# A change to a kernel

A Trainium2 kernel in raw Bass. Each change is traced through the code before it is run; then its result is given, and at the end why.

## The inputs

From the reference program:

~~~python
kernel_name = 'mk_seq_postln_d1_jaxref_r4_8a79c0'
~~~

The reference program's inputs, by name, type and shape:

~~~text
L0_attn_hidden_states: float32 [8, 1024, 256]
L0_attn_w_in: float32 [1024, 256]
L0_attn_w_conv: float32 [512, 1, 4]
L0_attn_w_xproj: float32 [96, 512]
L0_attn_w_dt: float32 [512, 64]
L0_attn_b_dt: float32 [512]
L0_attn_A_log: float32 [512, 16]
L0_attn_D: float32 [512]
L0_attn_w_out: float32 [256, 512]
L0_ffn_W_qkv: float32 [256, 768]
L0_ffn_b_qkv: float32 [768]
L0_ffn_W_gate: float32 [256, 8]
L0_ffn_b_gate: float32 [8]
L0_ffn_W_experts: float32 [8, 256, 256]
L0_ffn_b_experts: float32 [8, 256]
~~~

## The kernel

This version passes the check below. Parts that the changes do not touch are left out, as marked.

~~~python
from contextlib import ExitStack
import concourse.bass as bass
from concourse import mybir
F32 = mybir.dt.float32
BF16 = mybir.dt.bfloat16
F32R = mybir.dt.float32r
F16 = mybir.dt.float16
ALU = mybir.AluOpType
ACT = mybir.ActivationFunctionType
AX = mybir.AxisListType
P = 128
NB = 8
T = 1024
TT = T // P
H = 256
KH = H // P
DIN = 512
M = DIN // P
NS = 16
R = 64
KC = 4
PAD = KC - 1
HALF = 512
HEADS = 16
HD = H // HEADS
E = 8
QR = 3 * HD
# ... lines 28 to 33 left out
SEQ = (0, 2, 1, 3)
# ... lines 35 to 37 left out
Q_UP = 2.0 ** 15
XD = R + 2 * NS
QD = 64
# ... lines 41 to 46 left out
TB = 64
# ... lines 48 to 51 left out
VC = 32
EPS = 1e-5
# ... lines 54 to 67 left out
def mamba_phase(nc, d):
    with ExitStack() as ctx:
        def sb(name, shape, dt=F32):
            return ctx.enter_context(nc.sbuf_tensor(name, shape, dt))
        def sem(name):
            return ctx.enter_context(nc.semaphore(name))
        ps = ctx.enter_context(nc.psum_tensor("ps1", [P, 8, HALF], F32))
# ... lines 75 to 83 left out
        ident = sb("ident1", [P, P])
# ... lines 85 to 87 left out
        eps_col = sb("eps_col1", [P, 1])
# ... lines 89 to 111 left out
        s_const = sem("constants_ready1")
# ... lines 113 to 141 left out
        s_cr = tuple(sem(f"c_rep_loaded{g}") for g in range(CR))
        s_rep = tuple(sem(f"delta_rep_loaded{j}") for j in range(2 * QN))
# ... lines 144 to 152 left out
        s_o = sem("out_proj_done")
# ... lines 154 to 169 left out
        def _(sp):
# ... lines 171 to 177 left out
            def load_rep(b, m):
                sp.wait_ge(s_dl, b * M + (m + 1))
                sp.sem_inc(s_dls, 1)
# ... lines 181 to 185 left out
            def load_c(b, first, last):
                for n in range(first, last):
                    g = n % NG
                    sp.wait_ge(s_zc, b * U + (n * QN + CZ - (CR - 1) * QN))
                    if n == first:
                        sp.sem_inc(s_free_c, 1)
                    for q in range(QS):
                        sp.dma_start(c_rep[q * QD:(q + 1) * QD, n % CR, :],
                                     d["c"][ds(b, 1), g * QS + q, :].broadcast_to([QD, T])).then_inc(s_cr[n % CR], 16)
# ... lines 195 to 203 left out
            def units(b, more):
# ... lines 205 to 207 left out
                if more:
                    sp.wait_ge(s_o, (b + 1) * 4)
# ... lines 210 to 230 left out
            for r in range(2):
                sp.dma_start(eye[r * TB:(r + 1) * TB, :], d["ident"][0:TB, 0:TB]).then_inc(s_w, 16)
            sp.dma_start(ident[:, :], d["ident"]).then_inc(s_w, 16)
# ... lines 234 to 236 left out
            sp.wait_ge(s_const, 3)
# ... lines 238 to 250 left out
        def _(pool):
            pool.sem_inc(s_zc, CZ)
            pool.memset(one_col[:, :], 1.0).then_inc(s_const, 1)
            pool.memset(eps_col[:, :], EPS).then_inc(s_const, 1)
            pool.wait_ge(s_const, 2)
            pool.memset(w_dt[R:XD, :], 0.0).then_inc(s_const, 1)
            pool.wait_ge(s_const, 3)
            pool.memset(x_dbl[XD:XD + 1, :], 1.0).then_inc(s_const, 1)
            pool.wait_ge(s_const, 4)
            pool.memset(s_res[:, :, :], 0.0).then_inc(s_const, 1)
            pool.wait_ge(s_w, WEIGHTS)
            for m in range(M):
                pool.tensor_scalar(d_diag[:, m, :], ident[:, :], d_col[:, m:m + 1], None, ALU.mult).then_inc(s_const, 1)
            def conv(c):
# ... lines 265 to 268 left out
                for j in range(KC):
                    tap = tap_t if j else hs[:, m, :]
                    weight = w_conv[:, m, PAD - j:PAD - j + 1].broadcast_to([P, T - j])
                    mult = pool.tensor_tensor(tap[:, 0:T - j], h_raw[:, 0:T - j], weight, ALU.mult)
                    if j:
                        mult.then_inc(s_cvp, 1)
                        pool.wait_ge(s_cvp, at + (2 * j - 1))
                        pool.tensor_tensor(hs[:, m, j:T], hs[:, m, j:T], tap[:, 0:T - j], ALU.add).then_inc(s_cvp if j < KC - 1 else s_cvpd, 1)
# ... lines 277 to 289 left out
            with pool.Fori(0, NB - 1) as b:
# ... lines 291 to 294 left out
        def _(pe):
            pe.sem_inc(s_y, ZR // QN)
            pe.sem_inc(s_dbx, 1)
            def in_proj(col, bank, half, then):
                w, col = (w_hs, col) if col < M else (w_res, col - M)
                for k in range(KH):
                    mm = pe.matmul(ps[:, bank + half, :], w[:, k, col * P:(col + 1) * P],
                                   xT[:, k, half * HALF:(half + 1) * HALF], start=(k == 0), stop=(k == KH - 1))
                if half == 1:
                    mm.then_inc(then, 1)
            def dt_proj(m, to):
                for half in range(2):
                    mm = pe.matmul(ps[:, 2 * to + half, :], w_dt[:, m * P:(m + 1) * P],
                                   x_dbl[:, half * HALF:(half + 1) * HALF], start=True, stop=True)
                mm.then_inc(s_dt, 1)
            def turn_u(b, m, to):
                pe.wait_ge(s_u, b * M + (m + 1))
                for i in range(NI):
                    for r in range(2):
                        t = r * HALF + i * TB
                        mm = pe.matmul(ps[r * TB:(r + 1) * TB, 2 * to + i // 4, (i % 4) * P:(i % 4 + 1) * P], sp_w[:, t:t + TB],
                                       ident[:, :], start=True, stop=True)
                mm.then_inc(s_tr, 1)
            def dbx(b, k):
# ... lines 319 to 324 left out
                pe.sem_inc(s_free, 1)
                for i in range(NI):
                    for q in range(QS):
                        for r in range(2):
                            rows = slice(r * TB, (r + 1) * TB)
                            mm = pe.matmul(ps[q * QD:(q + 1) * QD, 2 + 2 * (k % 2) + r, i * TB:(i + 1) * TB],
                                           u_t[rows, i, m * P + j * QD:m * P + (j + 1) * QD],
                                           diag[rows, i, g * QS + q, :], start=True, stop=True)
                mm.then_inc(s_dbx, 1)
            def d_times_hs(m):
                for half in range(2):
                    pe.matmul(ps[:, half, :], d_diag[:, m, :], hs[:, m, half * HALF:(half + 1) * HALF],
                              start=True, stop=False, skip_group_check=True)
            def add(b, grp):
# ... lines 339 to 343 left out
                for half in range(2):
                    for j in range(QN):
                        mm = pe.matmul(ps[j * QD:(j + 1) * QD, half, :], eye[:, :],
                                       z[:, (grp * QN + j) % ZR, half * HALF:(half + 1) * HALF],
                                       start=False, stop=(g == NG - 1), skip_group_check=True)
                mm.then_inc(s_y, 1)
            def out_proj(b, t):
# ... lines 351 to 354 left out
                for m in range(M):
                    mm = pe.matmul(ps[:, 6 + a % 2, (t % 2) * H:(t % 2 + 1) * H],
                                   yg[:, m, t * P:(t + 1) * P], w_out[:, m, :], start=(m == 0), stop=(m == M - 1))
                if t % 2:
                    mm.then_inc(s_o, 1)
# ... lines 360 to 364 left out
            def prologue(c):
# ... lines 366 to 378 left out
                for n, m in enumerate(X_ORDER):
                    pe.wait_ge(s_hs, c * M + (n + 1))
                    for half in range(2):
                        mm = pe.matmul(ps[0:XD, 6 + half, :], w_xp[:, m, :], hs[:, m, half * HALF:(half + 1) * HALF],
                                       start=(n == 0), stop=(n == M - 1))
                mm.then_inc(s_xp, 1)
# ... lines 385 to 387 left out
                for i in range(NI):
                    for r in range(2):
                        t = r * HALF + i * TB
                        mm = pe.matmul(ps[r * TB:(r + 1) * TB, 4, i * NS:(i + 1) * NS], x_dbl[rows, t:t + TB],
                                       ident[rows, rows], start=True, stop=True)
                mm.then_inc(s_bt, 1)
# ... lines 394 to 441 left out
            with pe.Fori(0, NB - 1) as b:
# ... lines 443 to 452 left out
        def _(act):
# ... lines 454 to 459 left out
            act.sem_inc(s_da, AR)
            act.wait_ge(s_const, CONSTS)
            act.wait_ge(s_a, QS * M)
            act.activation(a_rep[:, :, :, :], a_rep[:, :, :, :], ACT.Copy, scale=-1.0).then_inc(s_a, 1)
# ... lines 464 to 477 left out
            def take_u(b, m):
                act.wait_ge(s_tr, b * M + (m + 1))
                act.activation(u_t[:, :, m * P:(m + 1) * P], pair(Y if m == 0 else XP).rearrange("p (i c) -> p i c", c=P),
                               ACT.Copy).then_inc(s_ut, 1)
# ... lines 482 to 491 left out
            def inv_std(b):
                act.wait_ge(s_ve, b + 1)
                act.activation(rstd[:, :], ln[:, 1, :], ACT.Ln, bias=eps_col[:, :]).then_inc(s_lv, 1)
                act.wait_ge(s_lv, b + 1)
                act.activation(rstd[:, :], rstd[:, :], ACT.Exp, scale=-0.5).then_inc(s_rs, 1)
            def ln_out(b, first, last):
# ... lines 498 to 500 left out
                for t in range(first, last):
                    act.wait_ge(s_xc, b * TT + (t + 1))
                    act.activation(x_nat[:, t, :], x_nat[:, t, :], ACT.Copy, scale=rstd[:, t:t + 1]).then_inc(s_x1, 1)
            def prologue(c):
                act.wait_ge(s_ih, c * M + 2)
                act.activation(h_raw, pair(IN), ACT.Copy).then_inc(s_he, 1)
# ... lines 507 to 510 left out
                act.activation(x_dbl[0:XD, :], pair(XP)[0:XD, :], ACT.Copy).then_inc(s_xd, 1)
# ... lines 512 to 547 left out
            with act.Fori(0, NB - 1) as b:
# ... lines 549 to 554 left out
        def _(dve):
            dve.sem_inc(s_z, SZ)
            dve.sem_inc(s_yg, 1)
            dve.wait_ge(s_w, WEIGHTS)
            dve.wait_ge(s_const, CONSTS)
            def conv(c, n):
# ... lines 561 to 564 left out
                for back in range(1, KC):
                    dve.wait_ge(s_cv, c * ((M - 1) * (KC - 1)) + (n * (KC - 1) + back))
                    dve.scalar_tensor_tensor(out=hs[:, m, back:T], in0=src[:, 0:T - back], scalar=w_conv[:, m, PAD - back:PAD - back + 1],
                                             in1=hs[:, m, back:T], op0=ALU.mult, op1=ALU.add)\
                       .then_inc(s_cv if back < KC - 1 else s_cvd, 1)
            def softplus(b, m):
                at = b * M + m
                to = delta[:, :]
# ... lines 573 to 575 left out
                dve.scalar_tensor_tensor(out=to, in0=pair(IN if m == 0 else XP), scalar=0.0, in1=to,
                                         op0=ALU.max, op1=ALU.add).then_inc(s_spc, 1)
                dve.wait_ge(s_spc, at * 2 + 2)
                dve.tensor_tensor(to, to, sp_e[:, :], ALU.subtract).then_inc(s_dl, 1)
                dve.wait_ge(s_dl, at + 1)
                dve.tensor_tensor(sp_w[:, :], to, hs[:, m, :], ALU.mult).then_inc(s_u, 1)
            def residual(b, a):
                dve.wait_ge(s_xn, (b + 1) * 16)
                dve.wait_ge(s_o, b * 4 + (a + 1))
                to = x_nat[:, 2 * a:2 * a + 2, :].rearrange("p t h -> p (t h)")
                dve.tensor_tensor(to, to, ps[:, 6 + a % 2, :], ALU.add).then_inc(s_r, 1)
# ... lines 587 to 597 left out
            def make_diag(c, part):
# ... lines 599 to 603 left out
                dve.tensor_tensor(diag[:, :, first:last, :],
                                  eye[:, :].unsqueeze(1).unsqueeze(1).broadcast_to([P, NI, 4, TB]),
                                  b_t[:, :, first:last].unsqueeze(3).broadcast_to([P, NI, 4, TB]), ALU.mult).then_inc(s_dg, 1)
# ... lines 607 to 639 left out
            with dve.Fori(0, NB - 1) as b:
# ... lines 641 to 648 left out
def attention_phase(nc, d):
    with ExitStack() as ctx:
        def sb(name, shape, dt=F32):
            return ctx.enter_context(nc.sbuf_tensor(name, shape, dt))
        def sem(name):
            return ctx.enter_context(nc.semaphore(name))
        ps = ctx.enter_context(nc.psum_tensor("ps2", [P, 8, HALF], F32))
        def pair(i):
            return ps[:, 2 * i:2 * i + 2, :].rearrange("p a b -> p (a b)")
        GV = H + E
        QUARTERS = P // VC
        w_qk = sb("w_qk", [P, 2, KH, 2 * H], F16)
        w_vg = sb("w_vg", [P, 2, KH, GV], F16)
        w_e = sb("w_e", [P, 2, KH, E * H], F16)
# ... lines 663 to 665 left out
        ident = sb("ident2", [P, P])
        low = sb("low", [P, E, E])
        eps_col = sb("eps_col2", [P, 1])
        x_in = sb("x_in", [P, TT, H])
        acc = sb("acc", [P, TT, H])
        x1T = sb("x1T", [P, 2, KH, T], F16)
        qk_parts = sb("qk_parts", [P, 2, 2, T], F16)
        q_st = sb("q_st", [P, HEADS, T], F16)
        k_st = sb("k_st", [P, HEADS, T], F16)
        v_all = sb("v_all", [P, TT, H])
        v_h = sb("v_h", [P, TT, VC])
# ... lines 677 to 682 left out
        m_hi = sb("m_hi", [P, TT], F16)
        m_parts = sb("m_parts", [P, 2, TT])
        m_rows = sb("m_rows", [2 * TT, P], F16)
        ones = sb("ones2", [P, P])
        tiny = sb("tiny", [P, 1])
        sq_e = sb("sq_e", [P, KH * E, H])
        diag_b = sb("diag_b", [P, 2 * KH, P])
# ... lines 690 to 696 stand in the diff
        sum_w = sb("sum_w", [P, KH, 2 + E])
        r_w = sb("r_w", [P, 2, 2 + E])
        probs = sb("probs", [P, TT, T])
        g_cmp = probs[:, 0, :].rearrange("p (s t e f) -> p s t e f", s=2, t=TT, e=E)
        combT = probs[0:E, 1, :]
        scaled = probs[:, 2, :].rearrange("p (s e n) -> p s e n", s=2, e=2)
        raw_e = probs[:, 0:4, :].rearrange("p t n -> p (t n)").rearrange("p (k n) -> p k n", k=KH)
# ... lines 704 to 710 stand in the diff
        stats = sb("stats2", [P, TT, 6])
        ln = sb("ln2", [P, 3, TT])
        rstd = sb("rstd2", [P, TT])
# ... lines 714 to 716 left out
        s_const = sem("constants_ready2")
# ... lines 718 to 760 left out
        s_mt = sem("max_transposed")
        s_mr = sem("max_rows_ready")
# ... lines 763 to 767 left out
        s_o = sem("o_taken")
        s_ot = sem("o_transposed")
        s_rc = sem("row_sum_inverted")
        s_nm = sem("head_normalised")
# ... lines 772 to 777 left out
        s_y = sem("out_tile_done")
        s_done = sem("out_stored")
        WEIGHTS = 16 * 5
# ... lines 781 to 791 stand in the diff
                sp.dma_start(x_in[:, :, :], d["x1"][ds(b + 1, 1)].rearrange("o (t p) h -> p (o t) h", p=P)).then_inc(s_x, 16)
            load_x(0)
            sp.dma_start(ident[:, :], d["ident"]).then_inc(s_wq, 16)
# ... lines 795 to 798 left out
            for dst, src in ((b_e, d["b_e"]), (b_vg, d["b_vg"].broadcast_to([P, GV]))):
                sp.dma_start(dst[:, :], src).then_inc(s_w, 16)
            sp.dma_start(low[:, :, :], d["low"]).then_inc(s_w, 16)
            sp.sem_inc(s_done, 16)
            sp.sem_inc(s_md, 16)
            sp.sem_inc(s_qst[0], 16)
            sp.sem_inc(s_qst[1], 16)
            def store_parts(b, pair_of):
# ... lines 807 to 811 left out
                for i in range(KH):
                    sp.wait_ge(s_qst[i], b * (16 * KH) + (16 * pair_of + 32))
                    sp.sem_inc(s_mark, 1)
            def load_stacks(b, c):
                for j in range(3):
                    for g in range(2):
                        for stack, part, first in ((q_st, QPART[j], 0), (k_st, KPART[j], H)):
                            row = first + c * HC * HD
                            sp.dma_start(stack[g * RG + j * HD:g * RG + (j + 1) * HD, c * HC:(c + 1) * HC, :],
                                         d["qk"][part, row:row + HC * HD, :].rearrange("(h r) t -> r h t", r=HD)
                                         ).then_inc(s_stk[min(c, 1)], 16)
            def max_rows(b, h):
                sp.wait_ge(s_mr, b * HEADS + h + 2)
                for part in range(2):
                    for half in range(2):
                        row = half * RG + QR + part
                        sp.dma_start(q_st[row:row + 1, ds(h, 1), half * HALF:(half + 1) * HALF].rearrange("p o (c q) -> p (o c) q", q=P),
                                     m_rows[part * TT + half * 4:part * TT + half * 4 + 4, :]).then_inc(s_md, 16)
# ... lines 830 to 832 left out
            sp.wait_ge(s_const, CONSTS)
# ... lines 834 to 837 left out
            with sp.Fori(0, NB - 1) as b:
# ... lines 839 to 841 left out
                with sp.Fori(1, HEADS) as h:
# ... lines 843 to 849 left out
            with sp.Fori(0, HEADS) as h:
# ... lines 851 to 853 left out
        @block.gpsimd
        def _(pool):
            pool.sem_inc(s_pv, TT)
# ... lines 857 to 865 stand in the diff
            pool.wait_ge(s_const, 3)
            pool.memset(v_h[:, :, HD:VC], 0.0).then_inc(s_const, 1)
            pool.wait_ge(s_const, 4)
            pool.memset(v_h[:, :, HD:HD + 1], 1.0).then_inc(s_const, 1)
# ... lines 870 to 872 left out
            with pool.Fori(0, NB) as b:
                for i in range(EU // 2):
                    to = x_in[:, i // 2, :]
                    done = b * EU + 2 * i + 4
                    pool.wait_ge(s_ec, b * (EU // 2) + (i + 1))
                    if i == 6:
                        pool.wait_ge(s_eba, b * 5 + 3)
                    for e in range(2):
                        pool.wait_ge(s_pa, done + e)
                        pool.tensor_tensor(to, to, scaled[:, i % 2, e, :], ALU.add).then_inc(s_pa, 1)
                with pool.Fori(0, HEADS) as h:
                    pool.wait_ge(s_ve, (b + 1) * TT)
                    for first, last in ((0, 5), (5, TT)):
                        pool.wait_ge(s_pv, (b * HEADS + h) * TT + last)
                        pool.tensor_copy(v_h[:, first:last, 0:HD], v_all[:, first:last, ds(h * HD, HD)]).then_inc(s_vh, 1)
        @block.tensor
        def _(pe):
# ... lines 890 to 892 left out
            def scores(b, h, qt, half):
                g = b * HEADS + h
                if half == 1:
                    pe.wait_ge(s_mx, g * TT + (qt + 1))
                mm = pe.matmul(ps[:, 2 * (qt % 2) + half, :], head(q_st, half, QR, h, qt * P, P),
# ... lines 898 to 907 stand in the diff
                    pe.wait_ge(s_md, g * 64 + 80)
                pe.wait_ge(s_p, g * (2 * TT) + (2 * kt + half + 1))
                pe.matmul(ps[:, 4 + half, :], head(k_st, half, QM, h, kt * P, P),
                          head(q_st, half, QM, h, half * HALF, HALF), start=True, stop=True).then_inc(s_st, 1)
            def weigh_v(b, h, kt):
                g = b * HEADS + h
# ... lines 914 to 924 stand in the diff
                g = b * HEADS + h
# ... lines 926 to 934 stand in the diff
                pe.wait_ge(s_mx, b * (HEADS * TT) + 2)
                for t in range(TT):
                    mm = pe.transpose(ps[:, 2 * k + t // 4, (t % 4) * P:(t % 4 + 1) * P],
                                      x_in[:, t, k * P:(k + 1) * P], ident[:, :])
                mm.then_inc(s_xt, 1)
            def qk_proj(b, n, half):
                mt = SEQ[n]
                if n == 0:
                    pe.wait_ge(s_xte, (b + 1) * KH)
                if n >= 2:
                    pe.wait_ge(s_parts, b * (2 * KH) + (n - 1))
# ... lines 946 to 952 stand in the diff
                if t < 4:
                    pe.wait_ge(s_parts, b * (2 * KH) + (3 + t // 2))
                else:
                    pe.wait_ge(s_ve, b * TT + (t - 3))
                for i, (k, w, x) in enumerate(TERMS):
                    mm = pe.matmul(ps[:, t % 4, 0:GV], x1T[:, x, k, t * P:(t + 1) * P], w_vg[:, w, k, :],
                                   start=(i == 0), stop=(i == len(TERMS) - 1))
                mm.then_inc(s_v, 1)
            def step(b, h, before, ahead, front):
                turned = ahead or h == HEADS - PRE
                for kt in range(TT):
                    for half in range(2):
# ... lines 965 to 978 stand in the diff
                        work(b + 1, *args)
            def heads(b, more):
                used(b, EU - 2)
                used(b, EU - 1)
                pe.wait_ge(s_stk[1], (b + 1) * (12 * 3 * 16))
                step(b, 0, False, True, {})
                for h in range(1, HEADS - PRE):
                    step(b, h, True, True, {})
                step(b, HEADS - 2, True, False, {} if not more else
                     {0: [(turn_x, (0,))], 1: [(turn_x, (1,))], 3: [(qk_proj, (0, 0))], 4: [(qk_proj, (0, 1))],
                      5: [(qk_proj, (1, 0))], 6: [(qk_proj, (1, 1))]})
                step(b, HEADS - 1, True, False, {} if not more else
                     {0: [(qk_proj, (2, 0))], 1: [(qk_proj, (2, 1))], 2: [(qk_proj, (3, 0))], 3: [(qk_proj, (3, 1))]})
                for kt in range(5, TT):
                    weigh_v(b, HEADS - 1, kt)
                if more:
                    for t in range(4):
                        v_proj(b + 1, t)
                turn_o(b, HEADS - 1)
            def used(b, u):
                pe.wait_ge(s_ec if u % 2 else s_ea, b * (EU // 2) + (u // 2 + 1))
            def experts(b):
                for t in range(4, TT):
                    v_proj(b, t)
                for t in range(TT):
                    for e2 in range(E // 2):
# ... lines 1005 to 1011 stand in the diff
                        for i, (k, w, x) in enumerate(TERMS):
                            mm = pe.matmul(ps[:, EBANK[u], :], x1T[:, x, k, t * P:(t + 1) * P],
# ... lines 1014 to 1027 stand in the diff
                        used(b, 5)
                        for q in range(TT):
                            mm = pe.transpose(ps[0:E, q // 4, (q % 4) * P:(q % 4 + 1) * P], comb[:, q, :], ident[:, :])
                        mm.then_inc(s_cbt, 1)
                    if t == 2:
                        pe.wait_ge(s_cbe, b + 1)
                        used(b, 6)
                        used(b, 7)
                        for q in range(TT):
                            mm = pe.matmul(ps[:, q // 2, (q % 2) * H:(q % 2 + 1) * H], combT[:, q * P:(q + 1) * P],
                                           b_e[:, :], start=True, stop=True)
                        mm.then_inc(s_eb, 1)
            pe.wait_ge(s_const, CONSTS)
# ... lines 1041 to 1051 left out
            for k in range(KH):
                mm = pe.matmul(ps[:, 6, 0:2 + E], ones[:, :], sum_w[:, k, :], start=(k == 0), stop=(k == KH - 1))
            mm.then_inc(s_vsum, 1)
# ... lines 1055 to 1058 left out
            experts(0)
            with pe.Fori(0, NB - 1) as b:
                heads(b, True)
                experts(b + 1)
            heads(NB - 1, False)
        @block.scalar
        def _(act):
            act.sem_inc(s_p, 2)
            act.sem_inc(s_mr, 1)
            act.sem_inc(s_o, 1)
            act.wait_ge(s_w, WEIGHTS)
            act.wait_ge(s_const, CONSTS)
            def inv_sqrt(to, chain, done, scale):
                act.activation(to, to, ACT.Ln, scale=scale, bias=tiny[:, :]).then_inc(chain, 1)
                act.wait_ge(chain, done + 1)
                act.activation(to, to, ACT.Exp, scale=-0.5).then_inc(chain, 1)
            act.wait_ge(s_qs, 10)
# ... lines 1076 to 1079 left out
            act.activation(w_vg[:, 0, :, 0:H], raw_vg[:, :, 0:H], ACT.Copy, scale=r_w[:, 0, 0:1]).then_inc(s_wa, 1)
            act.activation(w_vg[:, 0, :, H:GV], raw_vg[:, :, H:GV], ACT.Copy, scale=r_w[:, 0, 1:2]).then_inc(s_wa, 1)
            for e in range(E):
                act.activation(w_e[:, 0, :, e * H:(e + 1) * H], raw_e[:, :, e * H:(e + 1) * H], ACT.Copy,
                               scale=r_w[:, 0, 2 + e:3 + e]).then_inc(s_wa, 1)
            def exp_unit(b, h, kt, half):
                g = b * HEADS + h
                act.wait_ge(s_st, g * (2 * TT) + (2 * kt + half + 1))
                act.wait_ge(s_pv, g * TT + (kt + 1))
                act.activation(probs[:, kt, half * HALF:(half + 1) * HALF], ps[:, 4 + half, :], ACT.Exp,
                               scale=e_scale[:, h:h + 1]).then_inc(s_p, 1)
            def take_o(b, h):
# ... lines 1092 to 1110 stand in the diff
                for h in range(1, HEADS - 1):
                    step(b, h, True, True)
                step(b, HEADS - 1, True, False)
                take_o(b, HEADS - 1)
            def inv_std(b):
                act.wait_ge(s_mv, b + 1)
                act.activation(rstd[:, :], ln[:, 1, :], ACT.Ln, bias=eps_col[:, :]).then_inc(s_lv, 1)
                act.wait_ge(s_lv, b + 1)
                act.activation(rstd[:, :], rstd[:, :], ACT.Exp, scale=-0.5).then_inc(s_rs, 1)
            def ln_out(b, first, last):
# ... lines 1121 to 1123 left out
                for t in range(first, last):
                    act.wait_ge(s_yc, b * TT + (t + 1))
                    act.activation(att[:, t, :], att[:, t, :], ACT.Copy, scale=rstd[:, t:t + 1]).then_inc(s_y, 1)
            def experts(b, late):
                act.wait_ge(s_gl, b + 1)
                act.activation(gate[:, :, :], gate[:, :, :], ACT.Exp).then_inc(s_ge, 1)
                act.wait_ge(s_cbs, b + 1)
                for u in range(1, EU, 2):
                    i = u // 2
                    act.wait_ge(s_ex, b * EU + (u + 1))
                    act.wait_ge(s_pa, b * EU + (2 * i + 2))
                    for e in range(2):
                        mul = act.activation(scaled[:, i % 2, e, :], ps[:, EBANK[u], e * H:(e + 1) * H], ACT.Copy,
                                             scale=comb_s[:, u // 4, 2 * (u % 4) + e:2 * (u % 4) + e + 1])
                    mul.then_inc(s_ec, 1)
                    if u == 7:
                        act.wait_ge(s_cbt, b + 1)
                        act.activation(combT, pair(0)[0:E, :], ACT.Copy).then_inc(s_cbe, 1)
                    if u == 17 and late is not None:
                        inv_std(late)
                    if u in (19, 21, 23, 25) and late is not None:
                        ln_out(late, u - 19, u - 17)
                    if u == EU - 3:
# ... lines 1147 to 1156 stand in the diff
        def _(dve):
            dve.sem_inc(s_mx, 2)
            dve.sem_inc(s_ot, 1)
            dve.sem_inc(s_nm, 1)
# ... lines 1161 to 1167 left out
            def split_qk(b, n):
                down = 1.0 / Q_UP
# ... lines 1170 to 1175 left out
            def split_max(b, h, stage):
                g = b * HEADS + h
                down = 1.0 / Q_UP
# ... lines 1179 to 1182 left out
                if stage == 1:
                    dve.wait_ge(s_ms, g * 2 + 2)
                    dve.wait_ge(s_mr, g + 1)
                    dve.tensor_copy(m_parts[:, 0, :], m_hi[:, :])
                    dve.tensor_tensor(m_parts[:, 1, :], m_rest[:, :], m_hi[:, :], ALU.subtract).then_inc(s_mp, 1)
            def take_max(b, h, qt, before):
                if before and qt < 2:
                    split_max(b, h - 1, qt)
                    if qt == 0:
                        dve.wait_ge(s_ms, (b * HEADS + h - 1) * 2 + 2)
                dve.wait_ge(s_sc, (b * HEADS + h) * TT + (qt + 1))
# ... lines 1194 to 1205 stand in the diff
                    take_max(b, h + PRE, qt, True)
                    if qt == TT - 1 and before:
                        normalise(b, h - 1)
# ... lines 1209 to 1215 stand in the diff
                if more:
                    take_x(b + 1, 0)
                    take_x(b + 1, 1)
                    split_qk(b + 1, 0)
                normalise(b, HEADS - 3)
                if more:
                    for mt in (1, 2, 3):
                        split_qk(b + 1, mt)
                normalise(b, HEADS - 2)
                if more:
                    for t in range(4):
                        take_v(b + 1, t)
                normalise(b, HEADS - 1)
            def add_experts(b, first, last):
                dve.wait_ge(s_nm, (b + 1) * HEADS + 1)
# ... lines 1231 to 1247 left out
            def experts(b, late):
# ... lines 1249 to 1254 left out
                dve.tensor_tensor(gate[:, :, :], gate[:, :, :], g_one[:, 0, :].unsqueeze(2).broadcast_to([P, TT, E]),
# ... lines 1256 to 1259 left out
                dve.reciprocal(g_one[:, 2, :], g_one[:, 1, :]).then_inc(s_g, 1)
                dve.wait_ge(s_g, at + 3)
                dve.tensor_tensor(gate[:, :, :], gate[:, :, :], g_one[:, 2, :].unsqueeze(2).broadcast_to([P, TT, E]),
                                  ALU.mult).then_inc(s_g, 1)
                dve.wait_ge(s_g, at + 4)
                other = gate[:, :, :].unsqueeze(2).broadcast_to([P, TT, E, E])
                own = gate[:, :, :].unsqueeze(3).broadcast_to([P, TT, E, E])
# ... lines 1267 to 1269 left out
                dve.tensor_tensor(g_cmp[:, 0, :, :, :], g_cmp[:, 0, :, :, :],
                                  low[:, :, :].unsqueeze(1).broadcast_to([P, TT, E, E]), ALU.mult).then_inc(s_g, 1)
# ... lines 1272 to 1279 left out
                dve.tensor_tensor(comb_s[:, :, :], comb[:, :, :], r_w[:, 1, 2:2 + E].unsqueeze(1).broadcast_to([P, TT, E]),
                                  ALU.mult).then_inc(s_cbs, 1)
                def join(t):
                    dve.wait_ge(s_pa, b * EU + (4 * t + 8))
                    dve.wait_ge(s_ea, b * (EU // 2) + (2 * t + 2))
# ... lines 1285 to 1287 left out
                for t in range(TT):
                    if late is not None and t < 4:
                        add_experts(late, 2 * t, 2 * t + 2)
                    for e2 in range(E // 2):
                        u = t * (E // 2) + e2
                        if e2 % 2 == 0:
                            i = b * (EU // 2) + u // 2
                            bank = ps[:, EBANK[u], :]
                            dve.wait_ge(s_ex, b * EU + (u + 1))
# ... lines 1297 to 1300 left out
                                dve.tensor_scalar(acc[:, t, :], bank[:, 0:H], comb_s[:, t, 0:1], None, ALU.mult).then_inc(s_es, 1)
                            else:
                                dve.wait_ge(s_ea, i)
# ... lines 1304 to 1311 stand in the diff
                                                     in1=acc[:, t, :], op0=ALU.mult, op1=ALU.add).then_inc(s_ea, 1)
                    if t < 4 and late is not None:
                        ln_sums(late, 2 * t, 2 * t + 2)
# ... lines 1315 to 1318 left out
                    if t == 2:
                        dve.wait_ge(s_eb, b + 1)
                        for to, first, last in ((x_in, 4, 6), (x_in, 6, 8), (x_in, 3, 4), (acc, 2, 3), (acc, 0, 2)):
                            if to is acc and first == 2:
                                dve.wait_ge(s_ea, b * (EU // 2) + 6)
                            if to is acc and first == 0:
                                dve.wait_ge(s_fa, b * TT + 2)
                            to = to[:, first:last, :].rearrange("p t h -> p (t h)")
                            bias = ps[:, first // 2, (first % 2) * H:(first % 2 + last - first) * H]
                            dve.tensor_tensor(to, to, bias, ALU.add).then_inc(s_eba, 1)
# ... lines 1329 to 1331 left out
            for mt in range(2 * KH):
                dve.tensor_scalar(diag_b[:, mt, :], ident[:, :], b_qk[:, mt:mt + 1], None, ALU.mult).then_inc(s_qs, 1)
            dve.wait_ge(s_qs, 1)
            dve.tensor_reduce(sum_qk[:, :, :], sq_qk.rearrange("p k (g c) -> p k g c", c=HD), AX.X, ALU.add).then_inc(s_qs, 1)
# ... lines 1336 to 1343 left out
            dve.tensor_reduce(r_qk[:, 1, :], b_sq.rearrange("p (g c) -> p g c", c=HD), AX.X, ALU.add).then_inc(s_qs, 1)
# ... lines 1345 to 1353 left out
            for k in range(KH):
                raw_g = raw_qk[:, k, :].rearrange("p (g c) -> p g c", c=HD)
                dve.scalar_tensor_tensor(out=raw_g, in0=raw_g, scalar=QW_UP, in1=r_qk[:, 0, :].unsqueeze(2).broadcast_to([P, groups, HD]),
                                         op0=ALU.mult, op1=ALU.mult).then_inc(s_qs, 1)
            b_g = b_row[:, :].rearrange("p (g c) -> p g c", c=HD)
            dve.scalar_tensor_tensor(out=b_g, in0=b_g, scalar=Q_UP, in1=r_qk[:, 0, :].unsqueeze(2).broadcast_to([P, groups, HD]),
# ... lines 1360 to 1364 left out
            dve.reciprocal(e_scale[:, :], e_scale[:, :]).then_inc(s_qs, 1)
            dve.wait_ge(s_qs, 17)
            dve.tensor_tensor(b_st[:, :], b_row[:, :], b_hi[:, :], ALU.subtract).then_inc(s_qs, 1)
            dve.tensor_scalar(e_scale[:, :], e_scale[:, :], HD ** -0.5 / Q_UP ** 2, None, ALU.mult)
            dve.wait_ge(s_qs, 18)
            dve.tensor_copy(b_st[0:1, :], b_hi[0:1, :])
# ... lines 1371 to 1380 left out
            dve.reciprocal(r_w[:, 1, :], r_w[:, 0, :]).then_inc(s_vi, 1)
# ... lines 1382 to 1391 left out
                dve.scalar_tensor_tensor(out=w_e[:, 1, :, e * H:(e + 1) * H], in0=raw_e[:, :, e * H:(e + 1) * H],
                                         scalar=r_w[:, 0, 2 + e:3 + e], in1=w_e[:, 0, :, e * H:(e + 1) * H],
                                         op0=ALU.mult, op1=ALU.subtract).then_inc(s_we, 1)
# ... lines 1395 to 1403 stand in the diff
                ln_sums(NB - 1, 2 * i, 2 * i + 2)
            ln_stats(NB - 1)
def build(nc, d):
    d["c"] = nc.dram_tensor("c_scratch", (NB, NS, T), F32, kind="Internal").ap()
    d["qk"] = nc.dram_tensor("qk_halves", (2, 2 * KH * P, T), F16, kind="Internal").ap()
    d["x1"] = nc.dram_tensor("x1_rows", (NB + 1, T, H), F32, kind="Internal").ap()
    mamba_phase(nc, d)
    attention_phase(nc, d)
def kernel(**inputs):
# ... lines 1413 to 1425 left out
    low = np.broadcast_to(np.tril(np.ones((E, E), np.float32), -1), (P, E, E))
    arrays = {
        "x": x, "xT": x.transpose(0, 2, 1),
        "w_in": a["L0_attn_w_in"].T, "w_xp": a["L0_attn_w_xproj"].T, "w_dt": a["L0_attn_w_dt"].T,
        "w_out": a["L0_attn_w_out"].T, "w_conv": per_channel(a["L0_attn_w_conv"][:, 0, :]),
        "b_dt": per_channel(a["L0_attn_b_dt"]), "d": per_channel(a["L0_attn_D"]),
        "a_log": per_channel(a["L0_attn_A_log"]),
        "ident": np.eye(P, dtype=np.float32), "row_sel": row_sel.reshape(3 * 2 * NS, 2 * NS, P).astype(ml_dtypes.bfloat16),
        "w_qk": qkv[:, 0:2 * H], "w_vg": np.concatenate([qkv[:, 2 * H:], a["L0_ffn_W_gate"]], axis=1),
        "b_qk": bq[0:2 * H].reshape(2 * KH, P).T, "b_vg": np.concatenate([bq[2 * H:], a["L0_ffn_b_gate"]])[None, :],
# ... lines 1436 to 1444 left out
    d["out"] = nc.dram_tensor("out", (NB, T, H), F32, kind="ExternalOutput").ap()
    d["x1"] = nc.dram_tensor("x1_scratch", (NB, T, H), F32, kind="Internal").ap()
    d["qk"] = nc.dram_tensor("qk_scratch", (3, 2 * KH * P, T), BF16, kind="Internal").ap()
# ... lines 1448 to 1450 left out
~~~

## The check

Each version is built for the chip and then run in the instruction-level simulator with its race detector on. The run must end, and the outputs must be finite and agree with the reference within bounds. A version can fail by a data race, a semaphore race, a deadlock, NaN or inf, wrong values, a read of memory that it has not written, or a refusal by the build. The simulator fills memory that was never written with NaN and refuses most reads of bytes that still belong to an earlier tile.

## Change 1, to the kernel above

~~~diff
--- before.py
+++ after.py
@@ -690,7 +690,7 @@
         b_row = sb("b_row", [P, 2 * H])
         b_hi = sb("b_hi", [P, 2 * H], F16)
         b_st = sb("b_st", [P, 2 * H], F16)
-        b_one = sb("b_one", [2, HALF], F16)
+        b_one = sb("b_one", [P, HALF], F16)
         sum_qk = sb("sum_qk", [P, KH, 2 * HEADS])
         r_qk = sb("r_qk", [P, 2, 2 * HEADS])
         e_scale = sb("e_scale", [P, HEADS])
@@ -704,7 +704,7 @@
         raw_qk = probs[:, 4, :].rearrange("p (k n) -> p k n", k=KH)
         raw_vg = probs[:, 5, 0:KH * GV].rearrange("p (k n) -> p k n", k=KH)
         o_sb = sb("o_sb", [P, T // QUARTERS])
-        r_sum = sb("r_sum", [P, 2, QUARTERS, 1])
+        r_sum = sb("r_sum", [P, 2, 2, QUARTERS, 1])
         att = sb("att", [P, TT, H])
         sq_qk = probs[:, 6, :].rearrange("p (k n) -> p k n", k=KH)
         sq_vg = probs[:, 7, 0:KH * GV].rearrange("p (k n) -> p k n", k=KH)
@@ -781,11 +781,15 @@
         CONSTS = 5
         PRE = 2
         EU = TT * E // 2
-        EARLY = tuple(u for u in range(13, EU) if u % 2 or u in (16, 20, 22, 24, 26, 28))
+        EARLY = (13, 15, 18, 20, 22, 24, 26, 28)
         EBANK = tuple((u + 4) % 8 if u < 8 else 4 + u % 3 for u in range(EU))
         EPREV = tuple(max((v for v in range(u) if EBANK[v] == EBANK[u]), default=None) for u in range(EU))
         TERMS = tuple((k, w, x) for k in range(KH) for w, x in ((0, 0), (0, 1), (1, 0)))
         block = ctx.enter_context(nc.Block())
+        def o_bank(h):
+            return 6 + h % 2
+        def max_bank(h):
+            return 6 + h % 2 if h else 7
         @block.sync
         def _(sp):
             def load_x(b):
@@ -857,9 +861,10 @@
             pool.sem_inc(s_pa, 4)
             pool.memset(ones[:, :], 1.0)
             pool.memset(tiny[:, :], 1e-30)
-            pool.memset(b_one[:, :], Q_UP)
-            pool.memset(eps_col[:, :], EPS).then_inc(s_const, 1)
+            pool.memset(eps_col[:, :], EPS)
+            pool.memset(b_one[:, :], 0.0).then_inc(s_const, 1)
             pool.wait_ge(s_const, 1)
+            pool.memset(b_one[0:2, :], Q_UP)
             pool.memset(k_st[QR - HD:RG, :, :], Q_UP).then_inc(s_const, 1)
             pool.wait_ge(s_const, 2)
             pool.memset(k_st[RG + QR - HD:P, :, :], Q_UP).then_inc(s_const, 1)
@@ -898,10 +903,11 @@
                                head(k_st, half, QR, h, half * HALF, HALF), start=True, stop=True)
                 if half == 0:
                     mm.then_inc(s_sc, 1)
-            def turn_max(b, h, normalised):
-                pe.wait_ge(s_nm, normalised + 1)
+            def turn_max(b, h):
+                if h >= 2:
+                    pe.wait_ge(s_o, b * HEADS + h)
                 pe.wait_ge(s_mp, b * HEADS + h + 1)
-                pe.transpose(ps[0:2 * TT, 7, 0:P], m_parts[:, :, :].rearrange("p c t -> p (c t)"), ident[:, :]).then_inc(s_mt, 1)
+                pe.transpose(ps[0:2 * TT, max_bank(h), 0:P], m_parts[:, :, :].rearrange("p c t -> p (c t)"), ident[:, :]).then_inc(s_mt, 1)
             def scores_t(b, h, kt, half):
                 g = b * HEADS + h
                 if kt == 0 and half == 0:
@@ -914,11 +920,11 @@
                 pe.wait_ge(s_p, g * (2 * TT) + (2 * kt + 4))
                 if kt in (0, 5):
                     pe.wait_ge(s_vh, g * 2 + (1 + kt // 5))
-                if kt == 0:
-                    pe.wait_ge(s_o, g + 1)
+                if kt == 0 and h >= 2:
+                    pe.wait_ge(s_nm, g)
                 n = T // QUARTERS
                 for j in range(QUARTERS):
-                    mm = pe.matmul(ps[VC * j:VC * (j + 1), 6, 0:n], v_h[:, kt, :], probs[:, kt, j * n:(j + 1) * n],
+                    mm = pe.matmul(ps[VC * j:VC * (j + 1), o_bank(h), 0:n], v_h[:, kt, :], probs[:, kt, j * n:(j + 1) * n],
                                    start=(kt == 0), stop=(kt == TT - 1), skip_group_check=True)
                 mm.then_inc(s_pv, 1)
             def turn_o(b, h, turned=False):
@@ -926,9 +932,8 @@
                 if turned:
                     pe.wait_ge(s_mr, g + 4)
                 pe.wait_ge(s_o, g + 2)
-                pe.wait_ge(s_nm, g + 1)
                 for i in range(2):
-                    mm = pe.transpose(ps[:, 7, i * P:(i + 1) * P], o_sb[:, i * P:(i + 1) * P], ident[:, :])
+                    mm = pe.transpose(ps[:, o_bank(h), i * P:(i + 1) * P], o_sb[:, i * P:(i + 1) * P], ident[:, :])
                 mm.then_inc(s_ot, 1)
             def turn_x(b, k):
                 pe.wait_ge(s_x, (b + 1) * 16)
@@ -946,7 +951,7 @@
                 for i, (k, w, x) in enumerate(TERMS):
                     pe.matmul(ps[:, 2 * (n % 2) + half, :], w_qk[:, w, k, mt * P:(mt + 1) * P],
                               x1T[:, x, k, half * HALF:(half + 1) * HALF], start=(i == 0), stop=False)
-                mm = pe.matmul(ps[:, 2 * (n % 2) + half, :], b_st[0:2, mt * P:(mt + 1) * P], b_one[:, :], start=False, stop=True)
+                mm = pe.matmul(ps[:, 2 * (n % 2) + half, :], b_st[:, mt * P:(mt + 1) * P], b_one[:, :], start=False, stop=True)
                 if half == 1:
                     mm.then_inc(s_qk, 1)
             def v_proj(b, t):
@@ -965,14 +970,12 @@
                         scores_t(b, h, kt, half)
                         if ahead:
                             scores(b, h + PRE, kt, 1 - half)
-                    if before and kt < 2:
+                    if before and kt < 3:
                         weigh_v(b, h - 1, 5 + kt)
-                    if before and kt == 1:
-                        weigh_v(b, h - 1, TT - 1)
                     if kt >= 3:
                         weigh_v(b, h, kt - 3)
-                    if turned and kt == 3:
-                        turn_max(b, h + 1, b * HEADS + h - 1 if before else b * HEADS)
+                    if turned and kt == 4:
+                        turn_max(b, h + 1)
                     if before and kt == 6:
                         turn_o(b, h - 1, turned)
                     for work, args in front.get(kt, ()):
@@ -1005,7 +1008,7 @@
                         u = t * (E // 2) + e2
                         if EPREV[u] is not None:
                             used(b, EPREV[u])
-                        if u == 3:
+                        if u == 2:
                             pe.wait_ge(s_nm, b * HEADS + 1)
                         if u == 4:
                             pe.wait_ge(s_ve, (b + 1) * TT)
@@ -1014,14 +1017,14 @@
                                            w_e[:, w, k, e2 * 2 * H:(e2 + 1) * 2 * H], start=(i == 0), stop=(i == len(TERMS) - 1))
                         mm.then_inc(s_ex, 1)
                         if u in EARLY:
-                            unit = EARLY.index(u)
+                            unit = 2 * EARLY.index(u)
                             if unit == 0:
                                 pe.wait_ge(s_stk[0], (b + 1) * (12 * 16))
                                 pe.wait_ge(s_eba, (b + 1) * 5)
-                            for half in range(2):
-                                scores(b, unit // TT, unit % TT, 1 - half)
+                            for half in range(4):
+                                scores(b, unit // TT, unit % TT + half // 2, 1 - half % 2)
                             if unit == TT + 4:
-                                turn_max(b, 0, b * HEADS)
+                                turn_max(b, 0)
                     if t == 1:
                         pe.wait_ge(s_cb, b + 1)
                         used(b, 4)
@@ -1092,19 +1095,19 @@
                 g = b * HEADS + h
                 act.wait_ge(s_pv, g * TT + 2 * TT)
                 act.wait_ge(s_ot, g + 1)
-                act.activation(o_sb[:, :], ps[:, 6, 0:T // QUARTERS], ACT.Copy).then_inc(s_o, 1)
+                act.activation(o_sb[:, :], ps[:, o_bank(h), 0:T // QUARTERS], ACT.Copy).then_inc(s_o, 1)
             def take_max(b, h):
                 g = b * HEADS + h
                 act.wait_ge(s_mt, g + 1)
                 act.wait_ge(s_md, g * 64 + 16)
-                act.activation(m_rows[:, :], ps[0:2 * TT, 7, 0:P], ACT.Copy).then_inc(s_mr, 1)
+                act.activation(m_rows[:, :], ps[0:2 * TT, max_bank(h), 0:P], ACT.Copy).then_inc(s_mr, 1)
             def step(b, h, before, turned):
                 for kt in range(TT):
                     for half in range(2):
                         exp_unit(b, h, kt, half)
-                        if before and kt == 2 and half == 0:
+                        if before and kt == 4 and half == 0:
                             take_o(b, h - 1)
-                        if turned and kt == 4 and half == 0:
+                        if turned and kt == 5 and half == 1:
                             take_max(b, h + 1)
             def heads(b):
                 step(b, 0, False, True)
@@ -1147,10 +1150,10 @@
                         take_max(b, 0)
                 act.wait_ge(s_pa, (b + 1) * EU + 4)
             experts(0, None)
-            with act.Fori(0, NB - 1) as b:
+            heads(0)
+            with act.Fori(1, NB) as b:
+                experts(b, b - 1)
                 heads(b)
-                experts(b + 1, b)
-            heads(NB - 1)
             inv_std(NB - 1)
             ln_out(NB - 1, 0, TT)
         @block.vector
@@ -1194,12 +1197,12 @@
                 dve.tensor_reduce(neg_max[:, qt:qt + 1], pair(qt % 2), AX.X, ALU.max, negate=True).then_inc(s_mx, 1)
             def normalise(b, h):
                 g = b * HEADS + h
-                o = ps[:, 7, 0:2 * P].rearrange("p (i j c) -> p i j c", i=2, c=VC)
+                o = ps[:, o_bank(h), 0:2 * P].rearrange("p (i j c) -> p i j c", i=2, c=VC)
                 to = att[:, :, ds(h * HD, HD)].rearrange("p (j i) c -> p i j c", i=2)
                 dve.wait_ge(s_ot, g + 2)
-                dve.reciprocal(r_sum[:, :, :, :], o[:, :, :, HD:HD + 1]).then_inc(s_rc, 1)
+                dve.reciprocal(r_sum[:, h % 2, :, :, :], o[:, :, :, HD:HD + 1]).then_inc(s_rc, 1)
                 dve.wait_ge(s_rc, g + 1)
-                dve.tensor_tensor(to, o[:, :, :, 0:HD], r_sum[:, :, :, :].broadcast_to([P, 2, QUARTERS, HD]),
+                dve.tensor_tensor(to, o[:, :, :, 0:HD], r_sum[:, h % 2, :, :, :].broadcast_to([P, 2, QUARTERS, HD]),
                                   ALU.mult).then_inc(s_nm, 1)
             def step(b, h, before):
                 for qt in range(TT):
@@ -1209,7 +1212,7 @@
             def heads(b, more):
                 dve.wait_ge(s_done, (b + 1) * 16)
                 step(b, 0, False)
-                with dve.Fori(1, HEADS - PRE) as h:
+                for h in range(1, HEADS - PRE):
                     step(b, h, True)
                 for stage in range(2):
                     split_max(b, HEADS - 1, stage)
@@ -1304,8 +1307,9 @@
                                 dve.scalar_tensor_tensor(out=acc[:, t, :], in0=bank[:, 0:H], scalar=comb_s[:, t, 2 * e2:2 * e2 + 1],
                                                          in1=acc[:, t, :], op0=ALU.mult, op1=ALU.add).then_inc(s_es, 1)
                         if u in EARLY:
-                            unit = EARLY.index(u)
-                            take_max(b, unit // TT, unit % TT, unit >= TT)
+                            unit = 2 * EARLY.index(u)
+                            for unit in (unit, unit + 1):
+                                take_max(b, unit // TT, unit % TT, unit >= TT)
                         if e2 % 2 == 0:
                             dve.wait_ge(s_es, i + 1)
                             dve.scalar_tensor_tensor(out=acc[:, t, :], in0=bank[:, H:2 * H], scalar=comb_s[:, t, 2 * e2 + 1:2 * e2 + 2],
@@ -1395,9 +1399,11 @@
             for t in range(4):
                 take_v(0, t)
             experts(0, None)
-            with dve.Fori(0, NB - 1) as b:
+            heads(0, True)
+            with dve.Fori(1, NB - 1) as b:
+                experts(b, b - 1)
                 heads(b, True)
-                experts(b + 1, b)
+            experts(NB - 1, NB - 2)
             heads(NB - 1, False)
             for i in range(4):
                 add_experts(NB - 1, 2 * i, 2 * i + 2)
~~~

### Trace

1. The hunks, in order.
- `b_one` grows from [2, HALF] to [P, HALF].
- `r_sum` gains a second slot.
- `EARLY` becomes 8 entries; `o_bank` and `max_bank` are new (banks 6 and 7).
- Pool memsets are reordered: `b_one` is zeroed, then rows 0:2 set to `Q_UP`.
- `turn_max` waits `s_o` instead of `s_nm` and changes bank; `weigh_v` waits `s_nm`; `turn_o` drops its `s_nm` wait.
- `qk_proj` bias matmul uses all 128 rows of `b_st` and `b_one`.
- PE `step`: `weigh_v(h-1, 7)` moves to kt 2, `turn_max` to kt 4.
- PE `experts`: the `s_nm` wait moves from u 3 to u 2; two score units per `EARLY` entry.
- ACT: new banks, `take_o` at kt 4, `take_max` at (5,1), batch loop rotated.
- DVE: new banks and `r_sum` slot, head loop unrolled, two `take_max` per entry, batch loop rotated.

2. Space and constants. `[2, HALF]` already reserves its bytes on every partition, so only `r_sum` grows, from 32 to 64 bytes. The zero memset of `b_one` raises `s_const` to 1, Pool waits for 1, then writes `b_one[0:2]`. The next `k_st` memset raises it to 2. Is the unsignalled `b_one[0:2]` covered? The Trainium skill's GPSIMD page says each core takes its share of instruction N+1 only after its share of N, and completion needs all eight cores, so the `k_st` increment covers it. The increments still total 5 = `CONSTS`, and PE waits for `CONSTS`.

3. Bias matmul with K=128. Who writes `b_st` rows 2..127? `dve.tensor_tensor(b_st[:, :], b_row[:, :], b_hi[:, :], ALU.subtract)` writes every row; the passing code therefore reads `b_row` and `b_hi` over all partitions. Only row 0 is then replaced by `b_hi[0:1, :]`. Rows 2 and up meet zero in `b_one`. They are finite residuals of an F16 split, so they add 0, and rows 0 and 1 give the former sum.

4. Semaphore bases. `s_nm`, `s_ot` and `s_o` start at 1, so head g's event brings each to g+2. `s_mr` starts at 1 (`take_max(g)` gives g+2), `s_pv` at 8, `s_md` at 16, `s_mx` at 2, `s_p` at 2.

5. Bank life, middle trip b=0, h=5. PE kt 0..2 issues `weigh_v(4, 5..7)` into bank 6. At kt 3 `weigh_v(5, 0)` starts bank 7 after `s_nm >= 5`, which is `normalise(3)`, the last reader of bank 7. ACT `take_o(4)` waits `s_pv >= 48`, all eight of head 4. At kt 4 `turn_max(6)` goes to bank 6 after `s_o >= 6`, exactly `take_o(4)`. ACT `take_max(6)` makes `s_mr` 8; `turn_o(4)` at kt 6 waits `s_mr >= 8` and `s_o >= 6`. `normalise(4)` waits `s_ot >= 6`. Next step, `weigh_v(6, 0)` waits `s_nm >= 6`, which is `normalise(4)`. Each owner of bank 6 is fenced from the next.

6. First heads, where the new waits are skipped. `turn_max(0)` writes bank 7. `EBANK` puts only u=3 there, and `used(b, 5)` waits for `s_ec` of u=5, later than u=3 on ACT. `turn_max(1)`, also bank 7, comes after `scores_t(0,0)` has waited `s_md >= 80`; that DMA follows `take_max(0)`. `weigh_v(1, 0)` follows the same wait for g=1, hence `take_max(1)`. `weigh_v(0, 0)` takes bank 6 last used by u=29; `used(b, EU-2)` and `used(b, EU-1)` cover both readers. `turn_max(2)` waits `s_o >= 2`, `take_o(0)`.

7. Batch edge. Heads 14 and 15 finish in banks 6 and 7. Expert u=2 is the first to take bank 6, and now waits `s_nm >= b*16+1`, which is `normalise` of the previous head 15. With the wait left at u=3 bank 6 would be open; the move closes it. Banks 4 and 5 for u=0 and 1 follow the final `weigh_v`, whose `s_p >= g*16+18` means every exponential was taken.

8. Does the later ACT placement deadlock? `take_o(h-1)` follows exp (4,0), whose scores PE issued before `turn_max` at kt 4, and its `s_pv` target was issued by kt 2. PE then waits only on `take_o`. `take_max` follows exp (5,1), issued at PE kt 5, before `turn_o` at kt 6. `turn_max` also needs `s_mp`, made by DVE at `take_max(h+2, 1)`, whose scores came at kt 0 and 1. No cycle.

9. Tail of a batch. PE step 15, kt 3, waits `s_nm >= 15` plus the base: `normalise(13)`. DVE does `split_max(15)`, `take_x` twice, `split_qk(b+1, 0)`, then `normalise(13)`. The inputs of `take_x`, `split_qk` and `normalise(13)` were issued in step 14 (kt 0, 1, 4, and `turn_o(13)` at kt 6), those of `split_max(15)` in step 13. `qk_proj(3, 0)` at kt 2 needs the second `split_qk`, directly after `normalise(13)`, with input from step 14 kt 6. No loop forms. `turn_o(14)` has no `s_mr` wait, but head 14's maxima were read in step 13.

10. `r_sum` reuse. `reciprocal(h)` overwrites what the multiply of h-2 read. It waits `turn_o(h)`, later on PE than `weigh_v(h, 0)`, which waited for `normalise(h-2)`. Across batches the u=2 wait orders it. Shapes [P, 2, 4, 1] match `o[:, :, :, HD:HD+1]`.

11. `EARLY`. Eight entries of two units give 0..15: heads 0 and 1, eight tiles each. At u=13, unit 1 waits `s_mx >= 2`, the base. At u=15, unit 3 waits 4, units 0 and 1 taken by DVE at u=13. At u=28, unit 15 waits 16, so units 0..13, taken by u=26. Banks 0..3 are free since `s_eba` is waited at unit 0 and experts from u=8 use 4..6. Unit 12 occurs at u=26 and calls `turn_max(b, 0)`; its split is unit 9 at u=22. ACT reads it at `EU - 3` = 29. The DVE tuple `(unit, unit + 1)` is built before the name is rebound. The neighbour of unit 7 (u=20) is split stage 0 at unit 8 (u=22). Its waits are left out, but `neg_max` is read just as closely after tile 7 in `step`.

12. Loop rotation. ACT runs E0, H0, then E(b), H(b) for b=1..7. DVE runs E0, H0, pairs 1..6, E7, H7 with `more` false. Both equal the old sequences, with `late` = b-1. Unrolling DVE's heads makes `h % 2` a Python integer.

13. Weighing. No fault is found. The riskiest access is `turn_max` writing a bank that just held another head's output, closed by `pe.wait_ge(s_o, b * HEADS + h)`, with `turn_o` behind `s_mr` and the reuse behind `s_nm >= g`. The remaining doubt lies in left-out SP and split lines. The forecast is a pass.

Verdict before the run: it passes the check (chance of passing: 85 in 100).

### Result

The version passed the check. It also gave the right result on a Trainium2 chip.

## Why change 1 passed

A near version failed with a data race:

~~~text
PsumBankConflict: PSUM bank conflict (core 0): Activation READ(ps2) and the earlier PE WRITE(ps2) both use PSUM bank 6, partitions 0-31, and nothing orders them: the earlier instruction is PE instruction #19232 and engine Activation is only synchronized with PE instructions through #19230.
Prior Instruction I-9353 :  PE Matmult wait:S[o_taken]>=R[PE_tmp_9123] out=[dt.float32@ps2_set+3328:[[4096, 32], [1, 256]]] in=[dt.float32@probs_set:[[8192, 128], [1, 256]], dt.float32@v_h_set:[[256, 128], [1, 32]]] start_tensor_calc=True stop_tensor_calc=False tile_size=(128, 32) tile_position=(0, 0) 
[cut]
~~~

From that version to this one (the hunks that bear on the fault; 6 others are left out):

~~~diff
--- before.py
+++ after.py
@@ -787,4 +787,8 @@
         TERMS = tuple((k, w, x) for k in range(KH) for w, x in ((0, 0), (0, 1), (1, 0)))
         block = ctx.enter_context(nc.Block())
+        def o_bank(h):
+            return 6 + h % 2
+        def max_bank(h):
+            return 6 + h % 2 if h else 7
         @block.sync
         def _(sp):
@@ -900,8 +904,9 @@
                 if half == 0:
                     mm.then_inc(s_sc, 1)
-            def turn_max(b, h, normalised):
-                pe.wait_ge(s_nm, normalised + 1)
+            def turn_max(b, h):
+                if h >= 2:
+                    pe.wait_ge(s_o, b * HEADS + h)
                 pe.wait_ge(s_mp, b * HEADS + h + 1)
-                pe.transpose(ps[0:2 * TT, 7, 0:P], m_parts[:, :, :].rearrange("p c t -> p (c t)"), ident[:, :]).then_inc(s_mt, 1)
+                pe.transpose(ps[0:2 * TT, max_bank(h), 0:P], m_parts[:, :, :].rearrange("p c t -> p (c t)"), ident[:, :]).then_inc(s_mt, 1)
             def scores_t(b, h, kt, half):
                 g = b * HEADS + h
@@ -916,9 +921,9 @@
                 if kt in (0, 5):
                     pe.wait_ge(s_vh, g * 2 + (1 + kt // 5))
-                if kt == 0:
-                    pe.wait_ge(s_o, g + 1)
+                if kt == 0 and h >= 2:
+                    pe.wait_ge(s_nm, g)
                 n = T // QUARTERS
                 for j in range(QUARTERS):
-                    mm = pe.matmul(ps[VC * j:VC * (j + 1), 6, h % 2 * n:(h % 2 + 1) * n], v_h[:, kt, :], probs[:, kt, j * n:(j + 1) * n],
+                    mm = pe.matmul(ps[VC * j:VC * (j + 1), o_bank(h), 0:n], v_h[:, kt, :], probs[:, kt, j * n:(j + 1) * n],
                                    start=(kt == 0), stop=(kt == TT - 1), skip_group_check=True)
                 mm.then_inc(s_pv, 1)
@@ -927,8 +932,7 @@
                 if turned:
                     pe.wait_ge(s_mr, g + 4)
-                pe.wait_ge(s_o, g + 3)
-                pe.wait_ge(s_nm, g + 1)
+                pe.wait_ge(s_o, g + 2)
                 for i in range(2):
-                    mm = pe.transpose(ps[:, 7, i * P:(i + 1) * P], o_sb[:, i * P:(i + 1) * P], ident[:, :])
+                    mm = pe.transpose(ps[:, o_bank(h), i * P:(i + 1) * P], o_sb[:, i * P:(i + 1) * P], ident[:, :])
                 mm.then_inc(s_ot, 1)
             def turn_x(b, k):
@@ -1065,5 +1069,5 @@
             act.sem_inc(s_p, 2)
             act.sem_inc(s_mr, 1)
-            act.sem_inc(s_o, 2)
+            act.sem_inc(s_o, 1)
             act.wait_ge(s_w, WEIGHTS)
             act.wait_ge(s_const, CONSTS)
@@ -1092,17 +1096,17 @@
                 act.wait_ge(s_pv, g * TT + 2 * TT)
                 act.wait_ge(s_ot, g + 1)
-                act.activation(o_sb[:, :], ps[:, 6, h % 2 * (T // QUARTERS):(h % 2 + 1) * (T // QUARTERS)], ACT.Copy).then_inc(s_o, 1)
+                act.activation(o_sb[:, :], ps[:, o_bank(h), 0:T // QUARTERS], ACT.Copy).then_inc(s_o, 1)
             def take_max(b, h):
                 g = b * HEADS + h
                 act.wait_ge(s_mt, g + 1)
                 act.wait_ge(s_md, g * 64 + 16)
-                act.activation(m_rows[:, :], ps[0:2 * TT, 7, 0:P], ACT.Copy).then_inc(s_mr, 1)
+                act.activation(m_rows[:, :], ps[0:2 * TT, max_bank(h), 0:P], ACT.Copy).then_inc(s_mr, 1)
             def step(b, h, before, turned):
                 for kt in range(TT):
                     for half in range(2):
                         exp_unit(b, h, kt, half)
-                        if before and kt == 3 and half == 1:
+                        if before and kt == 4 and half == 0:
                             take_o(b, h - 1)
-                        if turned and kt == 4 and half == 1:
+                        if turned and kt == 5 and half == 1:
                             take_max(b, h + 1)
             def heads(b):
~~~

The easiest place to break is the overlap of two heads on PE and ACT: PE starts `weigh_v(h, 0)` at kt 3, while ACT copies head h-1 out in `take_o` at kt 4.

In the near version both heads used bank 6, split only by columns (`h % 2 * n`). `s_o` began at 2, so `pe.wait_ge(s_o, g + 1)` needed only `take_o(h-2)`. The message shows that matmul: it waits on `o_taken` and writes offset 3328 = 6*512 + 256, so an odd head's first product. The unnamed ACT read is likely `take_o(h-1)` on columns 0 to 255.

The rule is in the message and the Trainium skill's PSUM page: two engines clash by bank and quadrant, even on disjoint columns.

Here `return 6 + h % 2` puts the two heads in different banks. The next user of a bank is fenced: `turn_max(h+1)` waits for `take_o(h-1)` through `pe.wait_ge(s_o, b * HEADS + h)`, `turn_o(h-1)` waits on `s_mr`, and `weigh_v(h+1, 0)` waits for `normalise(h-1)` through `pe.wait_ge(s_nm, g)`. The earlier passing kernel kept one bank 6 but waited, with base 1, for `take_o(h-1)` itself.

The trace in hindsight. The forecast was right. Step 5 decided it: heads 4 and 5 lie in banks 6 and 7, and its counts recompute. It leaves unsaid that `take_o(4)` may run beside `weigh_v(5, 0)`, the overlap the near version exposed; step 13 ranks `turn_max` riskier.

Step 9 is false: "waits `s_nm >= 15` plus the base". For b=0 the wait is 15 with the base included; `normalise(13)` reaches 1+14 = 15, and 16 would be `normalise(14)`.

Step 8 is false at h=14: "made by DVE at `take_max(h+2, 1)`". For head 15 it comes from `split_max(b, HEADS - 1, stage)` after the loop.

Step 7 overstates the move: "With the wait left at u=3 bank 6 would be open". Before u=2, `v_proj(b, 4)` to `v_proj(b, 7)` wait on `s_ve` for `take_v(b, 0)` to `take_v(b, 3)` (the body of `take_v` is left out, but the counts fit). DVE issues these after `normalise(b, HEADS - 2)`, the last reader of bank 6, so bank 6 was already fenced there.

Steps 3 and 11 leaned on left-out lines for `b_row`, `b_hi` and the stage 0 split; the pass settles these for the run.

To carry over. When consecutive heads overlap across PE and ACT in PSUM, compare banks and quadrants rather than columns, and count from the semaphore's initial value which head's read each wait really covers.
